# A change to a kernel

A Trainium2 kernel in Tile for eight cores. Each change is traced through the code before it is run; then its result is given, and at the end why.

## The inputs

From the reference program:

~~~python
kernel_name = 'mk_adj_ffn_d1_adj_r2_994187'
~~~

The reference program's inputs, by name, type and shape, before any split over the cores:

~~~text
x: bfloat16 [8192, 128]
adj: bfloat16 [8192, 8192]
L0_gnn_W: bfloat16 [128, 128]
L0_ffn_ln1_w: bfloat16 [128]
L0_ffn_ln2_w: bfloat16 [128]
L0_ffn_wq: bfloat16 [128, 128]
L0_ffn_wk: bfloat16 [64, 128]
L0_ffn_wv: bfloat16 [64, 128]
L0_ffn_wo: bfloat16 [128, 128]
L0_ffn_router_w: bfloat16 [8, 128]
L0_ffn_w1: bfloat16 [8, 341, 128]
L0_ffn_w2: bfloat16 [8, 128, 341]
L0_ffn_w3: bfloat16 [8, 341, 128]
~~~

## The kernel

This version passes the check below.

~~~python
from contextlib import ExitStack
import ml_dtypes
import numpy as np
import concourse.bass as bass
from concourse import mybir
F32 = mybir.dt.float32
F16 = mybir.dt.float16
BF16 = mybir.dt.bfloat16
ACTF = mybir.ActivationFunctionType
ALU = mybir.AluOpType
AXX = mybir.AxisListType.X
NT, NC, NB = 8192, 8, 8
HID, NE = 341, 8
HF = HID * NE
NK = 22
PAIRS = [(t, e) for e in range(NE) for t in range(NK) if max(128 * t, HID * e) < min(128 * t + 128, HID * e + HID)]
NP = len(PAIRS)
SHIFT = -16.0
N_AT = 16
def input_shard_spec():
    return {}
def _tables():
    inv = 1.0 / 10000.0 ** (np.arange(0, 32, 2, dtype=np.float32) / 32)
    fr = np.outer(np.arange(NT, dtype=np.float32), inv)
    emb = np.concatenate([fr, fr], axis=-1).astype(np.float32)
    rope = np.zeros((NC, 128, NB, 2, 128), np.float32)
    for c in range(NC):
        for j, f in enumerate((np.cos, np.sin)):
            rope[c, :, :, j] = np.tile(f(emb[c::8]).T, (4, 1)).reshape(128, NB, 128)
    mask = np.zeros((NC, 128, 2, 2, 2, 32), np.float32)
    k = np.arange(128)
    key = 8 * (k % 16) + k // 16
    for c in range(NC):
        m = (key[:, None] <= 8 * np.arange(16)[None] + c).astype(np.float32)
        mask[c, :, :, 0, :, :16] = m[:, None, None]
        mask[c, :, :, 0, :, 16:] = 1.0
        mask[c, :, :, 1, :, 16:] = m[:, None, None]
    cst = np.zeros((128, NP + 2), np.float32)
    for n, (t, e) in enumerate(PAIRS):
        h = 128 * t + np.arange(128)
        cst[:, n] = 0.5 * ((h >= HID * e) & (h < HID * e + HID))
    dup = (np.arange(128) // 32) % 2
    cst[:, NP] = dup
    cst[:, NP + 1] = 1.0 - 2.0 * dup
    return rope.reshape(NC, 128, NB * 256), mask.reshape(NC, 128, 256).astype(ml_dtypes.bfloat16), cst
def _gnn_order():
    t_in = [4.3 + 1.59 * (n + 1) for n in range(4 * NB)]
    s_ok = [1e9] * NB
    free, slot, ready, left = list(range(N_AT)), {}, {}, {}
    todo = [(i, b) for i in range(NB) for b in range(NB)]
    order, t, n = [], 4.3, 0
    while n < 4 * NB or todo:
        if n < 4 * NB and t_in[n] <= t and free:
            i, q = divmod(n, 4)
            slot[i, q] = free.pop(0)
            t += 1.1
            ready[i, q] = t + 1.4
            left[i, q] = 2
            if q == 3:
                s_ok[i] = t + (7.0 if i < NB - 1 else 4.0)
            order.append(("T", i, q))
            n += 1
            continue
        for i, b in todo:
            if ready.get((i, b // 2), 1e9) <= t and s_ok[b] <= t:
                todo.remove((i, b))
                t += 0.55
                order.append(("P", i, b))
                left[i, b // 2] -= 1
                if not left[i, b // 2]:
                    free.append(slot[i, b // 2])
                break
        else:
            t += 0.05
    return order, slot
def kernel(tc, ins, outs):
    nc = tc.nc
    out = outs[0]
    rope_np, mask_np, cst_np = _tables()
    rope_d = nc.inline_tensor(rope_np, name="rope_tab")
    mask_d = nc.inline_tensor(mask_np, name="mask_tab")
    cst_d = nc.inline_tensor(cst_np, name="cst_tab")
    id_d = nc.inline_tensor(np.eye(128, dtype=np.float32), name="eye_tab")
    pid = nc.sync.partition_id()
    x_src = ins["x"][:, :].rearrange("(a p c) d -> c p a d", c=NC, p=128)[bass.ds(pid, 1)].rearrange("o p a d -> (o p) a d")
    a_src = ins["adj"][:, :].rearrange("(a p c) j -> c a p j", c=NC, p=128)[bass.ds(pid, 1)]
    rope_src = rope_d[:, :, :][bass.ds(pid, 1)].rearrange("o p (a f) -> (o p) a f", a=NB)
    out_v = out[:, :].rearrange("(a p c) d -> a p c d", p=128, c=NC)
    es = ExitStack()
    with es:
        sb = es.enter_context(tc.sbuf_pool(name="sb", bufs=1))
        wk = es.enter_context(tc.sbuf_pool(name="wk", bufs=2))
        ps = es.enter_context(tc.psum_pool(name="ps", bufs=1))
        def ps_s(shape, dt=F32, name="s"):
            return ps.tile(shape, dt, name=name, tag="s", bufs=2)
        def ps_m(shape, dt=F32, name="m"):
            return ps.tile(shape, dt, name=name, tag="m", bufs=1)
        x_bf = sb.tile([128, NB, 128], BF16, name="x_bf")
        nc.sync.dma_start(out=x_bf[:], in_=x_src)
        idf = sb.tile([128, 128], F32, name="idf")
        nc.scalar.dma_start(out=idf[:], in_=id_d[:, :])
        wg_n = sb.tile([128, 128], BF16, name="wg_n")
        nc.scalar.dma_start(out=wg_n[:], in_=ins["L0_gnn_W"][:, :])
        cst = sb.tile([128, NP + 2], F32, name="cst")
        nc.scalar.dma_start(out=cst[:], in_=cst_d[:, :])
        wq_n = sb.tile([128, 128], BF16, name="wq_n")
        nc.scalar.dma_start(out=wq_n[:], in_=ins["L0_ffn_wq"][:, :])
        wkv_n = sb.tile([128, 128], BF16, name="wkv_n")
        nc.scalar.dma_start(out=wkv_n[0:64, :], in_=ins["L0_ffn_wk"][:, :])
        nc.scalar.dma_start(out=wkv_n[64:128, :], in_=ins["L0_ffn_wv"][:, :])
        wo_n = sb.tile([128, 128], BF16, name="wo_n")
        nc.scalar.dma_start(out=wo_n[:], in_=ins["L0_ffn_wo"][:, :])
        rw_n = sb.tile([8, 128], BF16, name="rw_n")
        nc.scalar.dma_start(out=rw_n[:], in_=ins["L0_ffn_router_w"][:, :])
        ln_n = sb.tile([128, 2], BF16, name="ln_n")
        nc.scalar.dma_start(out=ln_n[:, 0:1], in_=ins["L0_ffn_ln1_w"].rearrange("(c o) -> c o", o=1))
        nc.scalar.dma_start(out=ln_n[:, 1:2], in_=ins["L0_ffn_ln2_w"].rearrange("(c o) -> c o", o=1))
        mask = sb.tile([128, 8, 32], BF16, name="mask")
        idb = sb.tile([128, 128], BF16, name="idb")
        nc.vector.tensor_copy(idb[:], idf[:])
        idh = sb.tile([128, 128], F16, name="idh")
        nc.vector.tensor_copy(idh[:], idf[:])
        mhalf = sb.tile([128, 8], F32, name="mhalf")
        nc.gpsimd.memset(mhalf[:], -0.5)
        shift = sb.tile([128, 1], F32, name="shift")
        nc.gpsimd.memset(shift[:], SHIFT)
        def powm(o, i, n):
            nc.gpsimd.tensor_tensor(o, i, mhalf[:, :n], ALU.pow)
        S_all = [sb.tile([128, NC, 128], F16, name=f"S{a}") for a in range(NB)]
        S_own = [sb.tile([128, 128], F16, name=f"So{a}") for a in range(NB)]
        KV = [sb.tile([128, NC, 192], F16, name=f"KV{a}") for a in range(NB)]
        KV_own = [sb.tile([128, 192], F16, name=f"KVo{a}") for a in range(NB)]
        Kp = [sb.tile([128, 8, 128], F16, name=f"Kp{a}") for a in range(NB)]
        QT = sb.tile([128, NB, 2, 128], F16, name="QT")
        V = [sb.tile([128, 8, 2, 33], F16, name=f"V{a}") for a in range(NB)]
        for a in range(NB):
            nc.gpsimd.memset(V[a][:, :, :, 32:33], 1.0)
        dinv = sb.tile([128, NB], F32, name="dinv")
        x1 = [sb.tile([128, 128], F32, name=f"x1_{a}") for a in range(NB)]
        mvx = sb.tile([128, NB, 2], F32, name="mvx")
        rrx = sb.tile([128, NB, 2], F32, name="rrx")
        R_all = [t[:].bitcast(BF16) for t in S_all]
        lsave = sb.tile([128, NB, 4], F32, name="lsave")
        diagP = []
        for t in range(4):
            P = sb.tile([128, 2, 2, 2, 128], BF16, name=f"dP{t}")
            if t:
                nc.gpsimd.memset(P[:].rearrange("p g s h q -> p (g s h) q")[:, :, 0 : 32 * t], 0.0)
            diagP.append(P)
        shared = [t[:] for t in S_all + KV]
        cc = es.enter_context(tc.collective(replica_groups=[list(range(NC))], shared_outs=shared, sems=3 * NB))
        def allgather(dst, src, slot):
            inc = cc.remote_dma_broadcast_einops(dst, src, remote_sem=cc.sems[slot], repeat="R p f -> S p R f")
            cc.wait_inc(cc.sems[slot], inc, acquire=[dst])
        acc = [ps.tile([128, 4, 128], F32, name=f"acc{i}", tag=f"acc{i}", bufs=1) for i in range(2)]
        acc_started = [False, False]
        def acc_mm(i, lhsT, rhs):
            t = acc[i % 2]
            nc.tensor.matmul(t[:, i // 2, :], lhsT, rhs, start=not acc_started[i % 2], stop=True, skip_group_check=True)
            acc_started[i % 2] = True
        gnn = ExitStack()
        atp = gnn.enter_context(tc.sbuf_pool(name="atp", bufs=1))
        anp = gnn.enter_context(tc.sbuf_pool(name="anp", bufs=4))
        AT_slots = [atp.tile([128, 2, NC, 128], BF16, name=f"at{i}") for i in range(N_AT)]
        s32 = atp.tile([128, NB, 128], F32, name="s32")
        order, slot = _gnn_order()
        WgT = sb.tile([128, 128], BF16, name="WgT")
        pw = ps_m([128, 128], BF16)
        nc.tensor.transpose(pw[:], wg_n[:], idb[:])
        nc.vector.tensor_copy(WgT[:], pw[:])
        mv0 = sb.tile([128, NB, 2], F32, name="mv0")
        for a in range(NB):
            st = wk.tile([128, 6], F32, name="st")
            nc.vector.bn_stats(st[:], x_bf[:, a, :])
            nc.vector.bn_aggr(mv0[:, a, :], st[:])
        ve0 = sb.tile([128, NB], F32, name="ve0")
        nc.vector.tensor_scalar(ve0[:], mv0[:, :, 1], 1e-5, None, ALU.add)
        r0 = sb.tile([128, NB], F32, name="r0")
        powm(r0[:], ve0[:], NB)
        def support(a):
            ln = wk.tile([128, 128], F16, name="ln")
            nc.vector.tensor_scalar(ln[:], x_bf[:, a, :], mv0[:, a, 0:1], r0[:, a : a + 1], ALU.subtract, ALU.mult)
            pt = ps_m([128, 128], F16)
            nc.tensor.transpose(pt[:], ln[:], idh[:])
            lnT = wk.tile([128, 128], F16, name="lnT")
            nc.vector.tensor_copy(lnT[:], pt[:])
            pp = ps_m([128, 128])
            nc.tensor.matmul(pp[:], lnT[:], WgT[:], start=True, stop=True)
            nc.vector.tensor_copy(s32[:, a, :], pp[:])
        rs = {}
        def transposes(a, q):
            if q == 0:
                rs[a] = wk.tile([128, 4], F32, name="rs")
            An = anp.tile([128, 2048], BF16, name="An")
            nc.sync.dma_start(out=An[:], in_=a_src[:, a].rearrange("o p j -> (o p) j")[:, q * 2048 : q * 2048 + 2048])
            junk = wk.tile([128, 2048], BF16, name="junk", bufs=1)
            nc.scalar.activation(junk[:], An[:], ACTF.Copy, accum_out=rs[a][:, q : q + 1])
            pt = ps_s([128, 2, NC, 128], BF16)
            Av = An[:].rearrange("p (b l c) -> p b c l", b=2, c=NC)
            for b2 in range(2):
                for c in range(NC):
                    nc.tensor.transpose(pt[:, b2, c, :], Av[:, b2, c, :], idb[:])
            at = AT_slots[slot[a, q]]
            nc.vector.tensor_copy(at[:].rearrange("p b c i -> p (b c i)"), pt[:].rearrange("p b c i -> p (b c i)"))
            if q == 3:
                r3 = wk.tile([128, 1], F32, name="r3")
                nc.vector.tensor_reduce(r3[:], rs[a][:], AXX, ALU.add)
                deg = wk.tile([128, 1], F32, name="deg")
                nc.vector.tensor_scalar(deg[:], r3[:], 1.0, None, ALU.add)
                powm(dinv[:, a : a + 1], deg[:], 1)
                nc.vector.tensor_scalar(S_own[a][:], s32[:, a, :], dinv[:, a : a + 1], None, ALU.mult)
                allgather(S_all[a][:], S_own[a][:], a)
                acc_mm(a, idh[:], S_own[a][:])
        def product(i, b):
            at = AT_slots[slot[i, b // 2]]
            for c in range(NC):
                acc_mm(i, at[:, b % 2, c, :], S_all[b][:, c, :])
        lnw = sb.tile([128, 2], F32, name="lnw")
        Wn = sb.tile([128, 3, 128], BF16, name="Wn")
        Wr = sb.tile([128, 3, 128], BF16, name="Wr")
        WvT = sb.tile([128, 64], BF16, name="WvT")
        WoT = sb.tile([128, 128], BF16, name="WoT")
        RwT = sb.tile([128, 8], F32, name="RwT")
        def att_weights():
            nc.sync.dma_start(out=mask[:], in_=mask_d[:, :, :][bass.ds(pid, 1)].rearrange("o p l -> (o p) l"))
            nc.vector.tensor_copy(lnw[:], ln_n[:])
            def rot_weights(m, src):
                for u in range(2):
                    wn = Wn[:, m, :].rearrange("c (g u f d) -> c g u f d", g=2, u=2, f=2)[:, :, u]
                    wr = Wr[:, m, :].rearrange("c (g u f d) -> c g u f d", g=2, u=2, f=2)[:, :, u]
                    nc.vector.tensor_copy(wn, src)
                    nc.vector.tensor_scalar(wr[:, :, 0, :], src[:, :, 1, :], -1.0, None, ALU.mult)
                    nc.vector.tensor_copy(wr[:, :, 1, :], src[:, :, 0, :])
            pt = ps_m([128, 128], BF16)
            nc.tensor.transpose(pt[:], wq_n[:], idb[:])
            qv = pt[:].rearrange("c (g h f d) -> c h g f d", g=2, h=2, f=2)
            for h2 in range(2):
                rot_weights(h2, qv[:, h2])
            pt = ps_m([128, 128], BF16)
            nc.tensor.transpose(pt[:], wkv_n[:], idb[:])
            rot_weights(2, pt[:, 0:64].rearrange("c (g f d) -> c g f d", g=2, f=2))
            nc.vector.tensor_copy(WvT[:], pt[:, 64:128])
            pt = ps_m([128, 128], BF16)
            nc.tensor.transpose(pt[:], wo_n[:], idb[:])
            nc.vector.tensor_copy(WoT[:], pt[:])
            pt = ps_m([128, 8], BF16)
            nc.tensor.transpose(pt[:], rw_n[:], idb[0:8, 0:8])
            nc.vector.tensor_copy(RwT[:], pt[:])
        def tail(a):
            rp = wk.tile([128, 2, 128], F32, name="rp", bufs=3)
            nc.sync.dma_start(out=rp[:].rearrange("p t l -> p (t l)"), in_=rope_src[:, a])
            t1 = wk.tile([128, 128], F32, name="t1")
            nc.vector.tensor_scalar(t1[:], acc[a % 2][:, a // 2, :], dinv[:, a : a + 1], 0.0, ALU.mult, ALU.max)
            nc.vector.tensor_tensor(x1[a][:], t1[:], x_bf[:, a, :], ALU.add)
            st = wk.tile([128, 6], F32, name="st")
            nc.vector.bn_stats(st[:], x1[a][:])
            nc.vector.bn_aggr(mvx[:, a, :], st[:])
            v2 = wk.tile([128, 2], F32, name="v2")
            nc.vector.tensor_scalar(v2[:, 0:1], mvx[:, a, 1:2], 1.0 + 1e-6, 1e-11, ALU.mult, ALU.add)
            nc.vector.tensor_scalar(v2[:, 1:2], mvx[:, a, 1:2], 1e-5, None, ALU.add)
            powm(rrx[:, a, :], v2[:], 2)
            hn = wk.tile([128, 128], F32, name="hn")
            nc.vector.tensor_scalar(hn[:], x1[a][:], mvx[:, a, 0:1], rrx[:, a, 0:1], ALU.subtract, ALU.mult)
            yield
            pt = ps_m([128, 128])
            nc.tensor.transpose(pt[:], hn[:], idf[:])
            hT = wk.tile([128, 2, 128], BF16, name="hT")
            nc.vector.tensor_scalar(hT[:, 0, :], pt[:], lnw[:, 0:1], None, ALU.mult)
            nc.vector.scalar_tensor_tensor(hT[:, 1, :], pt[:], lnw[:, 0:1], hT[:, 0, :], ALU.mult, ALU.subtract)
            yield
            pn = ps_m([128, 3, 128])
            for m in range(3):
                for u in range(2):
                    nc.tensor.matmul(pn[:, m, :], Wn[:, m, :], hT[:, u, :], start=(u == 0), stop=(u == 1))
            ta = wk.tile([128, 3, 128], F32, name="ta")
            nc.vector.tensor_tensor(ta[:], pn[:], rp[:, 0:1, :].to_broadcast([128, 3, 128]), ALU.mult)
            yield
            pr = ps_m([128, 512])
            prv = pr[:, 0:384].rearrange("p (m l) -> p m l", m=3)
            for m in range(3):
                for u in range(2):
                    nc.tensor.matmul(prv[:, m, :], Wr[:, m, :], hT[:, u, :], start=(u == 0), stop=(u == 1))
            for hf in range(2):
                for u in range(2):
                    nc.tensor.matmul(pr[64 * hf : 64 * hf + 64, 384:448], WvT[:], hT[:, u, 64 * hf : 64 * hf + 64], start=(u == 0), stop=(u == 1))
            tb = wk.tile([128, 3, 128], F32, name="tb")
            nc.vector.tensor_tensor(tb[:], prv, rp[:, 1:2, :].to_broadcast([128, 3, 128]), ALU.mult)
            nc.vector.tensor_copy(KV_own[a][:, 128:192], pr[:, 384:448])
            ks = wk.tile([128, 128], F32, name="ks")
            nc.vector.tensor_tensor(ks[:], ta[:, 2, :], tb[:, 2, :], ALU.add)
            k16 = wk.tile([128, 128], F16, name="k16")
            nc.vector.tensor_scalar(k16[:], ks[:], cst[:, NP + 1 : NP + 2], None, ALU.mult)
            nc.vector.scalar_tensor_tensor(KV_own[a][:, 0:128], ks[:], cst[:, NP : NP + 1], k16[:], ALU.mult, ALU.add)
            allgather(KV[a][:], KV_own[a][:], NB + a)
            nc.vector.tensor_tensor(QT[:, a], ta[:, 0:2, :], tb[:, 0:2, :], ALU.add)
            yield
            yield
            yield
            nc.vector.tensor_copy(Kp[a][:].rearrange("p s (c r) -> p s c r", c=NC), KV[a][:, :, 0:128].rearrange("p c (s r) -> p s c r", r=16))
            vt = wk.tile([128, 4, 128], F16, name="vt")
            nc.vector.tensor_copy(vt[:].rearrange("p s (c r) -> p s c r", c=NC), KV[a][:, :, 128:192].rearrange("p c (s r) -> p s c r", r=16))
            yield
            pv = ps_m([128, 4, 128], F16)
            for t in range(4):
                nc.tensor.transpose(pv[:, t, :], vt[:, t, :], idh[:])
            for h in range(2):
                nc.vector.tensor_copy(V[a][:, 4 * h : 4 * h + 4, :, 0:32], pv[:, :, 64 * h : 64 * h + 64].rearrange("p t (g d) -> p t g d", g=2))
            yield
        late = {}
        def moe_weights():
            moe = es.enter_context(tc.sbuf_pool(name="moe", bufs=1, reuse_waits="tile"))
            mwk = es.enter_context(tc.sbuf_pool(name="mwk", bufs=2, reuse_waits="tile"))
            late["mwk"] = mwk
            late["W1T"] = W1T = moe.tile([128, NK, 128], BF16, name="W1T")
            late["W3T"] = W3T = moe.tile([128, NK, 128], BF16, name="W3T")
            late["W2T"] = W2T = moe.tile([128, NP, 128], BF16, name="W2T")
            late["R_own"] = [moe.tile([128, 128], BF16, name=f"Ro{a}") for a in range(NB)]
            wn = []
            for n in ("L0_ffn_w1", "L0_ffn_w3"):
                w = mwk.tile([128, NK, 128], BF16, name="wn", bufs=2)
                nc.gpsimd.memset(w[32:64, NK - 1, :], 0.0)
                nc.gpsimd.memset(w[64:128, NK - 1, :], 0.0)
                src = ins[n][:, :, :].rearrange("e h c -> (e h) c")
                nc.sync.dma_start(out=w[:, 0 : NK - 1, :], in_=src[0 : 128 * (NK - 1)].rearrange("(t p) c -> p t c", p=128))
                nc.sync.dma_start(out=w[0 : HF - 128 * (NK - 1), NK - 1, :], in_=src[128 * (NK - 1) :])
                wn.append(w)
            w2n = mwk.tile([128, NK * 128], BF16, name="w2n", bufs=1)
            nc.gpsimd.memset(w2n[:, HF:], 0.0)
            nc.sync.dma_start(out=w2n[:, 0:HF].rearrange("c (e h) -> c e h", e=NE), in_=ins["L0_ffn_w2"][:, :, :].rearrange("e c h -> c e h"))
            yield
            yield
            for w, WT in zip(wn, (W1T, W3T)):
                for t0 in range(0, NK, 4):
                    n = min(4, NK - t0)
                    pt = ps_m([128, 4, 128], BF16)
                    for t in range(n):
                        nc.tensor.transpose(pt[:, t, :], w[:, t0 + t, :], idb[:])
                    nc.vector.tensor_copy(WT[:, t0 : t0 + n, :], pt[:, 0:n, :])
                    yield
            for p0 in range(0, NP, 4):
                n = min(4, NP - p0)
                pt = ps_m([128, 4, 128], BF16)
                for j in range(n):
                    t = PAIRS[p0 + j][0]
                    nc.tensor.transpose(pt[:, j, :], w2n[:, 128 * t : 128 * t + 128], idb[:])
                for j in range(n):
                    nc.vector.tensor_scalar(W2T[:, p0 + j, :], pt[:, j, :], cst[:, p0 + j : p0 + j + 1], None, ALU.mult)
                yield
        def post(a, yb):
            mwk, W1T, W3T, W2T, R_own = (late[n] for n in ("mwk", "W1T", "W3T", "W2T", "R_own"))
            pt = ps_m([128, 128], F16)
            nc.tensor.transpose(pt[:], yb[:].rearrange("p h d -> p (h d)"), idh[:])
            yT = mwk.tile([128, 128], F16, name="yT")
            nc.vector.tensor_copy(yT[:], pt[:])
            yr = mwk.tile([128, 128], F32, name="yr")
            nc.vector.tensor_scalar(yr[:], x1[a][:], mvx[:, a, 0:1], rrx[:, a, 1:2], ALU.subtract, ALU.mult)
            yield
            po = ps_m([128, 128])
            nc.tensor.matmul(po[:], yT[:], WoT[:], start=True, stop=True)
            xa = mwk.tile([128, 128], F32, name="xa")
            nc.vector.tensor_tensor(xa[:], po[:], yr[:], ALU.add)
            sq = mwk.tile([128, 128], F32, name="sq")
            ss = mwk.tile([128, 1], F32, name="ss")
            nc.vector.scalar_tensor_tensor(sq[:], xa[:], 1.0, xa[:], ALU.mult, ALU.mult, accum_out=ss[:])
            ms = mwk.tile([128, 1], F32, name="ms")
            nc.vector.tensor_scalar(ms[:], ss[:], 1.0 / 128, 1e-6, ALU.mult, ALU.add)
            rf = mwk.tile([128, 1], F32, name="rf")
            powm(rf[:], ms[:], 1)
            base = mwk.tile([128, 128], F32, name="base")
            nc.gpsimd.tensor_tensor(base[:], xa[:], x1[a][:], ALU.add)
            fl = mwk.tile([128, 128], F32, name="fl")
            nc.vector.tensor_scalar(fl[:], xa[:], rf[:], None, ALU.mult)
            yield
            pf = ps_m([128, 128])
            nc.tensor.transpose(pf[:], fl[:], idf[:])
            fTb = mwk.tile([128, 128], F16, name="fTb")
            nc.vector.tensor_scalar(fTb[:], pf[:], lnw[:, 1:2], None, ALU.mult)
            fT = mwk.tile([128, 128], F32, name="fT")
            nc.vector.tensor_scalar(fT[:], pf[:], lnw[:, 1:2], None, ALU.mult)
            yield
            pr = ps_m([128, 8])
            nc.tensor.matmul(pr[:], fT[:], RwT[:], start=True, stop=True)
            lg = mwk.tile([128, 8], F32, name="lg")
            nc.vector.tensor_copy(lg[:], pr[:])
            m8 = mwk.tile([128, 8], F32, name="m8")
            nc.vector.max(m8[:], lg[:])
            nm = mwk.tile([128, 1], F32, name="nm")
            nc.vector.tensor_scalar(nm[:], m8[:, 0:1], -1.0, None, ALU.mult)
            yield
            ex = mwk.tile([128, 8], F32, name="ex")
            Z = mwk.tile([128, 1], F32, name="Z")
            nc.scalar.activation(ex[:], lg[:], ACTF.Exp, bias=nm[:], accum_out=Z[:])
            em = mwk.tile([128, 8], F32, name="em")
            s2_ = mwk.tile([128, 1], F32, name="s2_")
            nc.vector.scalar_tensor_tensor(em[:], lg[:], m8[:, 1:2], ex[:], ALU.is_ge, ALU.mult, accum_out=s2_[:])
            den = mwk.tile([128, 1], F32, name="den")
            nc.vector.scalar_tensor_tensor(den[:], Z[:], 1e-9, s2_[:], ALU.mult, ALU.add)
            rd = mwk.tile([128, 1], F32, name="rd")
            nc.vector.reciprocal(rd[:], den[:])
            gt = mwk.tile([128, 8], F32, name="gt")
            nc.vector.tensor_scalar(gt[:], em[:], rd[:], None, ALU.mult)
            hh = [mwk.tile([128, 2, 128], BF16, name="hh", bufs=2 * NK // 2) for _ in range(NK // 2)]
            def act_part(n, h):
                th = mwk.tile([128, 2, 128], F32, name="th")
                nc.scalar.activation(th[:], h[:, 0:2], ACTF.Tanh, scale=0.5)
                qq = mwk.tile([128, 2, 128], F32, name="qq")
                nc.vector.scalar_tensor_tensor(qq[:], th[:], 1.0, h[:, 0:2], ALU.add, ALU.mult)
                nc.vector.tensor_tensor(hh[n][:], qq[:], h[:, 2:4], ALU.mult)
            pend = None
            for n in range(NK // 2):
                h = ps.tile([128, 4, 128], F32, name="h13", tag=f"acc{n % 2}", bufs=1)
                for j in range(2):
                    nc.tensor.matmul(h[:, j, :], W1T[:, 2 * n + j, :], fTb[:], start=True, stop=True)
                for j in range(2):
                    nc.tensor.matmul(h[:, 2 + j, :], W3T[:, 2 * n + j, :], fTb[:], start=True, stop=True)
                if pend:
                    act_part(*pend)
                pend = (n, h)
                yield
            act_part(*pend)
            yield
            prev = base
            for half in range(2):
                pm = ps_m([128, 4, 128])
                for e4 in range(4):
                    mine = [k for k in range(NP) if PAIRS[k][1] == 4 * half + e4]
                    for k in mine:
                        t = PAIRS[k][0]
                        nc.tensor.matmul(pm[:, e4, :], hh[t // 2][:, t % 2, :], W2T[:, k, :], start=(k == mine[0]), stop=(k == mine[-1]))
                for e4 in range(4):
                    e = half * 4 + e4
                    nxt = R_own[a] if e == NE - 1 else mwk.tile([128, 128], F32, name="mo")
                    nc.vector.scalar_tensor_tensor(nxt[:], pm[:, e4, :], gt[:, e : e + 1], prev[:], ALU.mult, ALU.add)
                    prev = nxt
                yield
            allgather(R_all[a], R_own[a][:], 2 * NB + a)
            nc.sync.dma_start(out=out_v[a], in_=R_all[a])
        SC = float(32.0**-0.5)
        def scores(a, s0):
            diag = s0 >= 8 * a
            q0 = 16 * (s0 - 8 * a) if diag else 0
            sc = ps_s([128, 2, 2, 2, 128])
            for s2 in range(2):
                s = s0 + s2
                for g in range(2):
                    gs = slice(64 * g, 64 * g + 64)
                    nc.tensor.matmul(sc[:, g, s2, :, q0:], Kp[s // 8][gs, s % 8, :], QT[gs, a, :, q0:], start=True, stop=True)
            P = diagP[q0 // 32] if diag else wk.tile([128, 2, 2, 2, 128], BF16, name="P", bufs=3)
            Pf = P[:].rearrange("p g s h q -> p (g s h) q")
            nc.scalar.activation(Pf[:, :, q0:], sc[:].rearrange("p g s h q -> p (g s h) q")[:, :, q0:], ACTF.Exp, scale=SC, bias=shift[:])
            if diag:
                nc.vector.tensor_tensor(Pf[:, :, q0 : q0 + 32], Pf[:, :, q0 : q0 + 32], mask[:], ALU.mult)
            return P
        ybs = {}
        cur = {}
        def values(a, s0, P):
            if s0 == 0:
                cur["O"] = ps.tile([128, 4, 33], F32, name="O", tag="o", bufs=1)
            O = cur["O"]
            for s2 in range(2):
                s = s0 + s2
                for g in range(2):
                    for h2 in range(2):
                        nc.tensor.matmul(
                            O[:, 2 * g + h2, :], P[:, g, s2, h2, :], V[s // 8][:, s % 8, g, :],
                            start=(s == 0 and g == 0 and h2 == 0), stop=True, skip_group_check=True,
                        )
            if s0 == 8 * a + 6:
                nc.vector.tensor_copy(lsave[:, a, :], O[:, :, 32])
                rl = wk.tile([128, 4], F32, name="rl")
                nc.vector.reciprocal(rl[:], lsave[:, a, :])
                yb = wk.tile([128, 4, 32], F16, name="yb", bufs=NB)
                nc.vector.tensor_tensor(yb[:], O[:, :, 0:32], rl[:].rearrange("p (h o) -> p h o", o=1).to_broadcast([128, 4, 32]), ALU.mult)
                ybs[a] = yb
        pos = 0
        emitted_tails = set()
        gens = []
        left = {i: NB for i in range(NB)}
        def gnn_step():
            nonlocal pos
            k, i, j = order[pos]
            if k == "T":
                transposes(i, j)
            else:
                product(i, j)
                left[i] -= 1
                if not left[i]:
                    gens.append(("tail", i, tail(i)))
            if pos in (3, 7, 11, 15, 19, 23, 27):
                support(1 + pos // 4)
            if pos == 30:
                att_weights()
            pos += 1
        def side_step():
            done = False
            for item in list(gens):
                kind, i, g = item
                try:
                    next(g)
                except StopIteration:
                    gens.remove(item)
                    if kind == "tail":
                        emitted_tails.add(i)
                done = True
                if kind != "tail":
                    break
            return done
        support(0)
        while 0 not in emitted_tails:
            if pos < len(order):
                gnn_step()
            side_step()
        quanta = [(a, s0) for a in range(NB) for s0 in range(0, 8 * a + 8, 2)]
        pend = []
        posted = 0
        stage = "gnn"
        for a, s0 in quanta:
            while a not in emitted_tails:
                if pos < len(order):
                    gnn_step()
                side_step()
            P = scores(a, s0)
            if len(pend) == 2:
                values(*pend.pop(0))
            pend.append((a, s0, P))
            if pos < len(order):
                gnn_step()
            if stage == "gnn":
                side_step()
                if len(emitted_tails) == NB:
                    gnn.close()
                    stage = "moe"
                    gens.append(("w", 0, moe_weights()))
            else:
                if not gens and posted in ybs:
                    gens.append(("post", posted, post(posted, ybs[posted])))
                    posted += 1
                side_step()
        for p in pend:
            values(*p)
        while gens or posted < NB:
            if not gens:
                gens.append(("post", posted, post(posted, ybs[posted])))
                posted += 1
            side_step()
~~~

## The check

Each version is built for the chip and then run in the instruction-level simulator with its race detector on. The run must end, and the outputs must be finite and agree with the reference within bounds. A version can fail by a data race, a semaphore race, a deadlock, NaN or inf, wrong values, a read of memory that it has not written, or a refusal by the build. The simulator fills memory that was never written with NaN and refuses most reads of bytes that still belong to an earlier tile. Tile gives a tile its slot at its first write; tiles of one tag take their slots in the order in which the code first writes them, while other ready work may be reordered; a deadlock over slots is found when the kernel is built.

## Change 1, to the kernel above

~~~diff
--- before.py
+++ after.py
@@ -6,6 +6,7 @@
 F32 = mybir.dt.float32
 F16 = mybir.dt.float16
 BF16 = mybir.dt.bfloat16
+F8 = mybir.dt.float8e4
 ACTF = mybir.ActivationFunctionType
 ALU = mybir.AluOpType
 AXX = mybir.AxisListType.X
@@ -15,7 +16,6 @@
 NK = 22
 PAIRS = [(t, e) for e in range(NE) for t in range(NK) if max(128 * t, HID * e) < min(128 * t + 128, HID * e + HID)]
 NP = len(PAIRS)
-SHIFT = -16.0
 N_AT = 16
 def input_shard_spec():
     return {}
@@ -122,8 +122,6 @@
         nc.vector.tensor_copy(idh[:], idf[:])
         mhalf = sb.tile([128, 8], F32, name="mhalf")
         nc.gpsimd.memset(mhalf[:], -0.5)
-        shift = sb.tile([128, 1], F32, name="shift")
-        nc.gpsimd.memset(shift[:], SHIFT)
         def powm(o, i, n):
             nc.gpsimd.tensor_tensor(o, i, mhalf[:, :n], ALU.pow)
         S_all = [sb.tile([128, NC, 128], F16, name=f"S{a}") for a in range(NB)]
@@ -193,8 +191,12 @@
                 rs[a] = wk.tile([128, 4], F32, name="rs")
             An = anp.tile([128, 2048], BF16, name="An")
             nc.sync.dma_start(out=An[:], in_=a_src[:, a].rearrange("o p j -> (o p) j")[:, q * 2048 : q * 2048 + 2048])
-            junk = wk.tile([128, 2048], BF16, name="junk", bufs=1)
-            nc.scalar.activation(junk[:], An[:], ACTF.Copy, accum_out=rs[a][:, q : q + 1])
+            if q < 3:
+                junk = wk.tile([128, 2048], BF16, name="junk", bufs=1)
+                nc.scalar.activation(junk[:], An[:], ACTF.Copy, accum_out=rs[a][:, q : q + 1])
+            else:
+                junk = wk.tile([128, 2048], BF16, name="junk8", bufs=1)
+                nc.vector.tensor_scalar(junk[:], An[:], 1.0, 0.0, ALU.mult, ALU.add, accum_out=rs[a][:, q : q + 1])
             pt = ps_s([128, 2, NC, 128], BF16)
             Av = An[:].rearrange("p (b l c) -> p b c l", b=2, c=NC)
             for b2 in range(2):
@@ -447,7 +449,7 @@
                     nc.tensor.matmul(sc[:, g, s2, :, q0:], Kp[s // 8][gs, s % 8, :], QT[gs, a, :, q0:], start=True, stop=True)
             P = diagP[q0 // 32] if diag else wk.tile([128, 2, 2, 2, 128], BF16, name="P", bufs=3)
             Pf = P[:].rearrange("p g s h q -> p (g s h) q")
-            nc.scalar.activation(Pf[:, :, q0:], sc[:].rearrange("p g s h q -> p (g s h) q")[:, :, q0:], ACTF.Exp, scale=SC, bias=shift[:])
+            nc.scalar.activation(Pf[:, :, q0:], sc[:].rearrange("p g s h q -> p (g s h) q")[:, :, q0:], ACTF.Exp, scale=SC)
             if diag:
                 nc.vector.tensor_tensor(Pf[:, :, q0 : q0 + 32], Pf[:, :, q0 : q0 + 32], mask[:], ALU.mult)
             return P
@@ -536,6 +538,10 @@
                     gens.append(("post", posted, post(posted, ybs[posted])))
                     posted += 1
                 side_step()
+                if not gens and posted in ybs:
+                    gens.append(("post", posted, post(posted, ybs[posted])))
+                    posted += 1
+                side_step()
         for p in pend:
             values(*p)
         while gens or posted < NB:
~~~

### Trace

1. Hunks in order.
 - `F8 = mybir.dt.float8e4` is added; no tile uses it.
 - `SHIFT` and the `shift` tile (sb, 4 bytes, padded to 32) with its GpSimd memset are removed.
 - In `transposes`, q = 3 now sums on VectorE, into a new wk tag `junk8`, [128, 2048] BF16, bufs=1, writing `rs[a][:, 3:4]`. q = 0..2 stay on ScalarE with `junk`.
 - The Exp in `scores` loses `bias=shift[:]`.
 - The main loop gains a second post-append and `side_step()` in the moe branch.

2. Removed shift. `shift` had one reader, the Exp in `scores`, and that operand is gone as well, so no name dangles. The Tanh in `act_part` already runs without a bias, so the call form is in use. Values: the result is exp(SC·s), written to BF16 with fp32 exponent range. `yb` is O times the reciprocal of O's column 32, so a common factor e^16 cancels. Could it overflow? That takes SC·s above about 88. q and k come from an RMS-normalised row through the weights; the input scale is not printed, but moderate weights give scores of a few units. Masked keys are multiplied by 0, which is harmful only if their exp is inf. Nothing printed points to that.

3. New VectorE sum. `nc.vector.tensor_scalar(junk[:], An[:], 1.0, 0.0, ALU.mult, ALU.add, accum_out=...)`: one SBUF input, an SBUF output and two immediates. The accumulator goes to F32 `rs`, so it is not a low-precision sum. Whether op1 is also the reduction or only elementwise, add with 0.0 gives the row sum. At q = 3 columns 0..2 come from ScalarE and column 3 from VectorE. `nc.vector.tensor_reduce(r3[:], rs[a][:], AXX, ALU.add)` then reads all four. The same-engine read after write of column 3 needs a semaphore, since the Trainium skill's VectorE page says the DRAIN does not make it safe. Tile tracks these accesses and emits that wait. The neighbour that follows, the copy from `pt` to `at`, shares no bytes with it.

4. `An` readers at q = 3: the VectorE sum and 16 PE transposes. The slot (anp, bufs=4) is released after both. Does this create a cycle? The sum needs only the DMA and the one `junk8` slot, whose release is an earlier VectorE sum; `pt` needs only a free `s` slot, whose release is an earlier VectorE copy or ScalarE Exp. No wait points back to a later instruction.

5. Which tag does the new tile get? `S_all` makes eight live tiles in a comprehension from a bufs=1 pool, told apart only by `name=f"S{a}"`. The name therefore acts as the tag, and `junk8` is a slot apart from `junk`: 2048·2 = 4096 bytes per partition. That is worth a byte sum, because AT slots and An already fill much of SBUF.

6. Pool sb, bytes per partition, padded to 32. PAIRS: 22 tiles plus 7 interior boundaries off a multiple of 128 gives NP = 29, so `cst` is 124, padded to 128.
 - x_bf 2048, idf 512, wg_n 256, cst 128: 2944.
 - wq_n, wkv_n, wo_n, rw_n 1024; ln_n 32; mask 512; idb and idh 512; mhalf 32: 5056.
 - S_all 16384: 21440. S_own 2048: 23488. KV 24576: 48064. KV_own 3072: 51136.
 - Kp 16384: 67520. QT 4096: 71616. V 8·1056 = 8448: 80064.
 - dinv 32, x1 4096, mvx 64, rrx 64, lsave 128: 84448. dP 4·2048 = 8192: 92640.
 - WgT 256, mv0 64, ve0 32, r0 32: 93024. lnw 32, Wn 768, Wr 768, WvT 128, WoT 256, RwT 32: 95008.

7. Pool wk with its bufs:
 - st 64, ln 512, lnT 512, rs 64, junk 4096, r3 64, deg 64: 5376.
 - rp 3·1024 = 3072: 8448. t1 1024, v2 64, hn 1024, hT 1024: 11584.
 - ta 3072, tb 3072: 17728. ks 1024, k16 512, vt 2048: 21312.
 - P 3·2048 = 6144: 27456. rl 64, yb 8·256 = 2048: 29568.
 - new junk8 4096: 33664.

8. GNN-phase pools, alive together with sb and wk until `gnn.close()`: AT 16·4096 = 65536, s32 4096, An 4·4096 = 16384, so 86016.

9. Totals. Before: sb with shift 95040, plus 29568, plus 86016, is 210624. After: 95008 + 33664 + 86016 = 214688. The Trainium skill's SBUF page gives 224 KiB active less 16 KiB of DMA-descriptor scratch, about 208 KiB = 212992. The old kernel fits with 2368 bytes to spare; the new one is over by 1696. Could padding explain this away? Without any padding the small tiles shrink by only several hundred bytes, not 1696: about 30 narrow slots (st, r3, deg, v2, rl, rs, dinv, lnw, ln_n and the like) each lose at most 28 bytes. Could lifetimes help? `yb`, `P`, `rp` and `junk8` are all tags of the one pool wk opened before atp and anp, and `quanta` starts while `order` is still being emitted, so P and AT coexist too.

10. Moe phase, as a cross-check: moe is 5632·2 + 7424 + 2048 = 20736 and mwk about 41.3 KB, together less than 86016, so the GNN phase sets the peak. The removed shift tile returns only 32 bytes.

11. Loop hunk. After the first `side_step()`, a second post may start only `if not gens`, and post a reads `ybs[posted]`, present only after its `values`. Two posts therefore never interleave, and `hh` at 22 slots covers two posts of 11. The "w" generator is appended once and finishes before the first post, so `late` is filled. The double step puts posts earlier on the `m` tag, whose single slot is taken in code order, and each `pt` or `pm` is read within its own step. The `acc` tags are reused only after the tails, which have all been emitted.

12. Weighing. Ordering, operands and names hold up; the exp range is a slight doubt. The byte sum decides: the build should run out of SBUF when atp and anp are placed beside sb and wk with `junk8`. The remaining uncertainty is the word "about" in the 208 KiB limit. The forecast is a refusal by the build for lack of space.

Verdict before the run: the build refuses it (chance of passing: 13 in 100).

### Result

The version was refused by the build.

~~~text
ValueError: Not enough space for pool "anp" with 16 kb per partition, max_allocated=0 in MemoryType.SB. There was 14.1875 kb per partition left
Pool allocated at kernel.py:161
~~~

## Trying a fix

Step 9 found it: pool "anp" needs 16 kb and 14.1875 kb was left, so 1856 bytes are missing, near its 1696. The 4096 bytes of `junk8` set it off. Sharing the never-read `junk` slot frees them and keeps the VectorE sum.

~~~diff
--- before.py
+++ after.py
@@ -196,5 +196,5 @@
                 nc.scalar.activation(junk[:], An[:], ACTF.Copy, accum_out=rs[a][:, q : q + 1])
             else:
-                junk = wk.tile([128, 2048], BF16, name="junk8", bufs=1)
+                junk = wk.tile([128, 2048], BF16, name="junk", bufs=1)
                 nc.vector.tensor_scalar(junk[:], An[:], 1.0, 0.0, ALU.mult, ALU.add, accum_out=rs[a][:, q : q + 1])
             pt = ps_s([128, 2, NC, 128], BF16)
~~~

Both sums now take one 4096-byte slot in turn, so the pools total 32 bytes less than in the passing kernel and `anp` fits. The new risk is a slot wait between ScalarE and VectorE at q = 3 and at the next q = 0; each points to an earlier sum that needs only its DMA and slots, so no cycle is expected. The unshifted Exp, the accumulator form and the earlier posts were hidden by the build error and leave some doubt. Chance of passing: 84 in 100.

The patched version passed the check.

The run confirms that the shared slot makes room and that the whole version passes; it was not run on a chip. No run tested the unshifted Exp or the second `side_step()` alone. The patch cures the shortage and keeps the VectorE sum. It gives up the overlap of that sum with the neighbouring ScalarE sums. The `at` tile, which VectorE overwrites next, could have taken the unread output instead; that is untested.

## Why change 1 failed

The rule is that of pool space: every pool open together counts, and `sb`, `wk` and `atp` are open when `anp` asks. A tag takes its own slot even if its data is never read. Before the change one `junk` slot served all four quarters. By the build's figure, that left 18592 bytes for `anp`, 2208 more than it needs.

On a chip. The build refuses this version, so no program exists and nothing reaches a chip.

The trace in hindsight. The forecast was right, and by the real cause. Steps 5 to 9 decided it: `junk8` as a separate 4096-byte slot, then the byte sum over the pools open together. The tile sizes recount correctly.

Step 9 is slightly off: "fits with 2368 bytes to spare" is 2208 by the message, and "over by 1696" is 1856; both miss the same 160 bytes, which no printed tile accounts for. Its "about 30 narrow slots" is also wrong: 15 slots carry padding, 296 bytes in all.

The result settles the doubt over "about" 208 KiB. The patched version keeps the Exp without `shift` and the doubled `side_step()`, so the doubt of step 2 and the slot questions of step 11 did not fail the check there.

To carry over. When a change gives a scratch tile a new name in a pool that stays open beside nearly full ones, add up in bytes every pool alive at once, because the new tag takes its own slot even for a result that nobody reads.
